# A change to a kernel

A Trainium2 kernel in raw Bass. Each change is traced through the code before it is run; then its result is given, and at the end why.

## The inputs

From the reference program:

~~~python
kernel_name = 'mk_cond_resid_d4_seqx_r4_44df15'
~~~

The reference program's inputs, by name, type and shape:

~~~text
x: float32 [8, 512, 256]
cond_1024: float32 [8, 256]
L0_cond_Wx: float32 [256, 256]
L0_cond_Wh: float32 [256, 256]
L0_cond_b: float32 [256]
L1_cond_Wx: float32 [256, 1024]
L1_cond_Wh: float32 [256, 1024]
L1_cond_b: float32 [1024]
L2_cond_w_q: float32 [256, 256]
L2_cond_b_q: float32 [256]
L2_cond_w_k: float32 [256, 256]
L2_cond_b_k: float32 [256]
L2_cond_w_v: float32 [256, 256]
L2_cond_b_v: float32 [256]
L2_cond_w_o: float32 [256, 256]
L2_cond_b_o: float32 [256]
L2_cond_w_f1: float32 [256, 1024]
L2_cond_b_f1: float32 [1024]
L2_cond_w_f2: float32 [1024, 256]
L2_cond_b_f2: float32 [256]
L2_cond_w_ada: float32 [256, 1536]
L2_cond_b_ada: float32 [1536]
L3_cond_gate_w: float32 [768, 4]
L3_cond_gate_b: float32 [4]
L3_cond_time_w: float32 [256, 8]
L3_cond_time_b: float32 [8]
L3_cond_ew1: float32 [4, 256, 1024]
L3_cond_eb1: float32 [4, 1024]
L3_cond_ew2: float32 [4, 1024, 256]
L3_cond_eb2: float32 [4, 256]
L3_cond_sw1: float32 [256, 1024]
L3_cond_sb1: float32 [1024]
L3_cond_sw2: float32 [1024, 256]
L3_cond_sb2: float32 [256]
~~~

## The kernel

This version passes the check below. Parts that the changes do not touch are left out, as marked.

~~~python
import itertools
import math
from contextlib import ExitStack
import numpy as np
import concourse.bass as bass
from concourse import mybir
fp32 = mybir.dt.float32
fp16 = mybir.dt.float16
bf16 = mybir.dt.bfloat16
u32 = mybir.dt.uint32
ALU = mybir.AluOpType
ACT = mybir.ActivationFunctionType
AX = mybir.AxisListType
P = 128
NB, T, D = 8, 512, 256
KC = D // P
CH = 16
NCH = T // CH
H, HD = 16, 16
FF = 1024
FC = FF // P
E, TOPK = 4, 2
NQ = T // P
EPS = 1e-7
MAXT = float(np.float32(1.0 - 1e-5))
ATMAX = math.atanh(MAXT)
# ... lines 27 to 31 left out
STEPS = (1 + TOPK) * FC
LEAD, HIDDEN, IN_NEXT = 3, 5, STEPS - 3
SPLIT_ACT, SPLIT_B = [(0, 0), (0, 2), (1, 0)], [(0, 1), (0, 3), (1, 1), (1, 2), (1, 3)]
class Signal:
    def __init__(self, nc, ctx, name, per=1):
        self.sem, self.per = ctx.enter_context(nc.semaphore(name)), per
    def at(self, round_, n=None):
        return self.sem, round_ * self.per + (self.per if n is None else n)
class Chain:
    def __init__(self, nc, ctx, name):
        self.sem, self.n = ctx.enter_context(nc.semaphore(name)), 0
    def link(self, ins):
        ins.then_inc(self.sem, 1)
        self.n += 1
        return ins
class Recurrence:
# ... lines 48 to 52 left out
    def __init__(self, nc, ctx, mem):
        sb = lambda n, s, d=fp32: mem.enter_context(nc.sbuf_tensor(n, s, d))
        self.banks = []
        def ps(n, w):
            self.banks.append(mem.enter_context(nc.psum_tensor(n, [P, 512], fp32))[:, :])
            return self.banks[-1][:, 0:w]
        self.XX = [sb(f"XX_{c}", [P, KC, CH * 2 * NB]) for c in range(3)]
        self.x1, self.x2 = ([sb(f"{n}_{par}", [P, KC, CH * NB]) for par in range(2)] for n in ("x1c", "x2c"))
        self.wx, self.wh = sb("wx", [P, KC, 4, D + D // 4]), sb("wh", [P, KC, 4, D + D // 4])
        self.bias = sb("bias", [P, D + D // 4])
# ... lines 63 to 70 left out
        self.sem = {n: ctx.enter_context(nc.semaphore(n)) for n in self.SIGNALS}
def recurrences(nc, R, F, Q, A, W):
    sem, LAG, SLOTS, PIECES = R.sem, R.LAG, R.SLOTS, T // 4
# ... lines 74 to 121 left out
                pe.wait_ge(sem["x1"], q + 1)
# ... lines 123 to 216 left out
                    dve.tensor_tensor(by_step(piece_of(R.x1, q)), halves(inputs(4 * q, 4))[:, :, :, 0, :], four_slots(4 * q, 0), ALU.add).then_inc(sem["x1"], 1)
# ... lines 218 to 250 left out
            act.dma_start(R.bias[:, O_R], A["bias"][:, O_R]).then_inc(sem["ld_bias"], 16)
# ... lines 252 to 269 left out
            act.dma_start(R.bias[:, 0:192], A["bias"][:, 0:192]).then_inc(sem["ld_bias"], 16)
# ... lines 271 to 353 left out
            F.stored(sp)
class Weights:
    def __init__(self, nc, ctx, A):
# ... lines 357 to 363 stand in the diff
            self.loads += self.pieces(self.of[name], A[name], shape)
        for name, width in (("bo", D), ("bf2", D), ("sb2", D)):
            self.of[name] = sb("W_" + name, [P, width])
# ... lines 367 to 372 left out
        self.vt = sb("vt", [P, NQ, H, 2 * HD])
        self.ones, self.half, self.mhalf = sb("ones_", [P, P]), sb("half", [P, 3 * H]), sb("mhalf", [P, NQ])
    @staticmethod
    def pieces(dst, src, shape):
        if len(shape) == 2 or shape[2] <= D:
            rows = 1 if shape[-1] == D else shape[1]
            return [(dst[:, k:k + rows], src[:, k:k + rows]) for k in range(0, shape[1], rows)]
        return [(dst[:, k, c:c + D], src[:, k, c:c + D]) for k in range(shape[1]) for c in range(0, shape[2], D)]
class AttentionInputs:
# ... lines 382 to 386 left out
    def __init__(self, nc, ctx, mem, A, W, x_dram, qkv_dram, ada_dram, mod_dram, last_rows):
        sb = lambda n, s: mem.enter_context(nc.sbuf_tensor(n, s, fp32))
        self.A, self.W = A, W
# ... lines 390 to 394 left out
        self.rows = sb("rows", [P, 2, D])
        self.x, self.z, self.zT = [sb(f"xr_{i}", [P, D + 1]) for i in range(2)], sb("zr", [P, D]), sb("zrT", [P, KC, P])
        self.zT_last, self.zT_first, self.s1_first = sb("zrT_last", [P, KC, P]), sb("zrT_first", [P, KC, P]), sb("s1_first", [P, 1])
        self.dump, self.qkv = sb("dumpr", [P, D]), sb("qkvr", [P, 3 * D])
        self.st6, self.mv, self.S = sb("st6r", [P, 6]), sb("mvr", [P, 2]), sb("Sr", [P, 16])
        self.minus, self.root = sb("minus", [P, 1]), sb("root", [P, 1])
        self.psA, self.psB = (mem.enter_context(nc.psum_tensor(n, [P, 512], fp32)) for n in ("psA", "psB"))
# ... lines 402 to 408 left out
    def at(self, name, chunk, n=None):
        return self.sig[name].at(chunk, n)
# ... lines 411 to 421 left out
    def load_conditioning(self, sp, j):
        cols = slice(2 * j * D, 2 * (j + 1) * D)
        for k in range(KC):
            sp.dma_start(self.wada[:, k, cols], self.A["w_ada"][:, k, cols]).then_inc(self.wada_in, 16)
    def load_products(self, sp, n):
        cols = slice(n * D, (n + 1) * D)
# ... lines 428 to 449 left out
        at = (c - self.GATHERED) * CH
# ... lines 451 to 499 left out
        at = (c - self.GATHERED) * CH
# ... lines 501 to 518 left out
        C = self.vector
# ... lines 520 to 535 left out
        C, c = self.vector, NCH - 1
# ... lines 537 to 566 left out
    def row_factors(self, dve, c):
        C, nz, s1 = self.vector, self.S[:, 8:9], self.S[:, 11:12] if c == NCH - 1 else self.S[:, 13:14]
# ... lines 569 to 575 left out
        made = dve.scalar_tensor_tensor(s1, nz, ATMAX, s1, ALU.min, ALU.mult)
# ... lines 577 to 580 left out
    def last_outputs(self, dve, which, n, banks, tile):
        c, cols = NCH - 2 + which, slice(n * D, (n + 1) * D)
# ... lines 583 to 597 left out
    def last_biased(self, pool, n, scaled):
        cols = slice(n * D, (n + 1) * D)
# ... lines 600 to 675 left out
    def vector_engine(self, dve):
        C = self.vector
        m, d, k, small, e, s1 = (self.S[:, i:i + 1] for i in (1, 5, 6, 9, 10, 13))
        def slot(i):
# ... lines 680 to 687 left out
            if i in (15, 19, 23):
                j = (i - 15) // 4
                dve.wait_ge(self.ada_ps, j + 1)
                bank, cols = (self.psB, self.psA)[j % 2], slice(j * 512, (j + 1) * 512)
# ... lines 692 to 699 left out
            for c, o in self.chunks(i):
# ... lines 701 to 717 left out
                if o in (23, 27, 31):
# ... lines 719 to 724 left out
                    cols = slice(third * D, (third + 1) * D)
                    self.raise_(dve.scalar_tensor_tensor(self.qkv[:, cols], self.psB[:, 0:D], s1, self.bqkv[:, cols], ALU.mult, ALU.add), "qkv_out")
        return slot
    def gpsimd_engine(self, pool, Q):
        W, C, S = self.W, self.gpsimd, self.S
        n, m, a, t, y, d, k, rn, nz, rstd, zz = (S[:, i:i + 1] for i in (0, 1, 2, 3, 4, 5, 6, 7, 8, 14, 15))
        half, mhalf = W.half[:, 0:1], W.mhalf[:, 0:1]
        def link(ins):
            C.link(ins)
            pool.wait_ge(C.sem, C.n)
        both = lambda out, x, z, op: link(pool.tensor_tensor(out, x, z, op))
        scaled = lambda out, x, c0, c1: link(pool.tensor_scalar(out, x, c0, c1, ALU.mult, ALU.add))
# ... lines 737 to 789 left out
class FirstHeads:
# ... lines 791 to 795 left out
        self.M, self.F, self.banks = M, F, banks
        self.scratch = mem.enter_context(nc.sbuf_tensor("squares", [P, 3 * D], fp32))
        self.sem = {n: ctx.enter_context(nc.semaphore("q_" + n)) for n in self.SIGNALS}
# ... lines 799 to 801 left out
    def at(self, name, q, back=0):
        if name in self.MADE_BY_VECTOR:
            return self.sem["vector"], 19 * q + self.MADE_BY_VECTOR[name] - back + (4 if q == NQ - 1 else 0)
        return self.sem["scalar"], 7 * q + self.MADE_BY_SCALAR[name] - back + ((2 if name == "sq" else 4) if q == NQ - 1 else 0)
# ... lines 806 to 811 left out
        q, last = divmod(c, 8)
# ... lines 813 to 823 left out
    def high(self, act, q, j):
        a, half = divmod(j, 2)
        heads = slice(half * H // 2, (half + 1) * H // 2)
# ... lines 827 to 835 left out
    def scalar_end(self, act, scaled):
        q, S = NQ - 1, self.M.S
# ... lines 838 to 857 left out
    def factors(self, dve, q, step):
# ... lines 859 to 861 left out
        made = self.at("tot", q)[1] + (0, 2, 4, 6, 7, 8)[step]
# ... lines 863 to 882 left out
    def scaled(self, dve, q, a):
        dve.wait_ge(*self.at("head_f", q))
        hf = self.hs[:, 1, q, a * H:(a + 1) * H].unsqueeze(2).to_broadcast([P, H, HD])
        dve.tensor_tensor(self.qkv[:, q, a], self.qkv[:, q, a], hf, ALU.mult).then_inc(self.sem["vector"], 1)
    def low(self, dve, q, j):
        a, half = divmod(j, 2)
        heads = slice(half * H // 2, (half + 1) * H // 2)
        dst = self.spl[:, a, q, heads].rearrange("p h (s t) d -> p h s t d", t=2)
        hi, lo = [(dst[:, :, 0, :, :], dst[:, :, 1, :, :]), (dst[:, :, :, 0, :], dst[:, :, :, 1, :])][a]
# ... lines 892 to 927 left out
    def bank(self, n):
        return self.banks[n % 4].bitcast(fp16)
    def transposes(self, pe, lo, hi):
        if lo == 0:
            pe.wait_ge(*self.at("lo", NQ - 2))
        for n in range(lo, hi):
            a, hp2 = self.parts[n]
# ... lines 935 to 941 left out
    def kept_busy(self, pe, n):
        for _ in range(n):
            pe.matmul(self.F.psA[:, :], self.F.wqkv[:, 0, 0:P], self.F.wqkv[:, 1, 0:512], start=True, stop=True)
# ... lines 945 to 956 left out
    def moved(self, copy, engine, n, raises):
        a, hp2 = self.parts[n]
        early = slice(0, (NQ - 1) * P)
        engine.wait_ge(self.sem["tr"], n + 1)
        copy(self.M.splT[:, a, 2 * hp2:2 * hp2 + 2, early], self.bank(n).rearrange("p (j t) -> p j t", j=2)[:, :, early]).then_inc(self.sem[raises], 1)
    def last_moved(self, copy, engine, a, raises):
        engine.wait_ge(self.sem["tr"], 8 + a + 1)
        copy(self.M.splT[:, a, :, (NQ - 1) * P:], self.bank(a).rearrange("p (h t) -> p h t", t=P)).then_inc(self.sem[raises], 1)
class Norm:
    def __init__(self, rows, mv, st6, squares):
        self.mv, self.st6, self.squares = mv, st6, squares
        self.X2, self.s1, self.n_, self.m_, self.t0, self.t1, self.al = (rows[:, i, :] for i in range(7))
class Stage:
# ... lines 970 to 984 stand in the diff
        self.nc, self.W, self.modrow, self.gateb = nc, W.of, W.modrow, W.gateb
        self.vt, self.ones, self.half, self.mhalf, self.I16 = W.vt, W.ones, W.half, W.mhalf, W.I16
        self.exp_scratch = sb("exp_scratch", [P, 1])
        self.big = sb("big", [P, NQ * 3 * D])
        self.qkv = self.big[:, :].rearrange("p (q a h d) -> p q a h d", q=NQ, a=3, h=H)
        self.spl, self.splT = sb("spl", [P, 2, NQ, H, 4, HD], fp16), sb("splT", [P, 2, H // 2, T], fp16)
        self.last_rows = self.spl[:, 0].rearrange("p q h s d -> p (q h s d)").bitcast(fp32)[:, 0:3 * D]
        self.acc, self.S = sb("acc", [P, 8, NQ]), sb("S", [P, 25, NQ])
# ... lines 993 to 995 left out
    def place(self, nc, mem):
        sb = lambda n, s, d=fp32: mem.enter_context(nc.sbuf_tensor(n, s, d))
        self.PS = [mem.enter_context(nc.psum_tensor(f"bank{i}", [P, 2, 512], fp32)) for i in range(4)]
        self.ada25 = sb("ada25", [P, 4, D])
        self.ew1, self.ew2 = [sb(f"ew1_{i}", [P, KC, FF]) for i in range(TOPK)], [sb(f"ew2_{i}", [P, FC, D]) for i in range(TOPK)]
        self.x3, self.x3T = sb("x3", [P, NQ, D]), sb("x3T", [P, KC, T])
        self.hidden = sb("hidden", [P, HIDDEN, T])
        self.weighted = sb("weighted", [P, NQ, D])
        self.eb2, self.eb1 = [sb(f"eb2_{i}", [P, D]) for i in range(TOPK)], sb("eb1s", [P, TOPK, FC])
        self.rows = [sb(f"x_{par}", [P, NQ, D + 1]) for par in range(2)]
        self.x, self.X2 = [t[:, :, 0:D] for t in self.rows], [t[:, :, D] for t in self.rows]
# ... lines 1007 to 1018 stand in the diff
        self.wm = sb("wm", [P, TOPK, NQ])
    def of_heads(self, name, batch, n=None):
        return self.sig[name].at(batch - 1, n)
    def bank(self, i):
        return self.PS[i // 2][:, i % 2, :]
    def sem(self, name):
        return self.sig[name].sem
# ... lines 1026 to 1033 left out
def tensor_round(pe, M, b, front, experts):
    e, bank, W, I = b - 1, M.bank, M.W, M.W["I"]
    at = lambda name, round_, n=None: M.sig[name].at(round_, n)
    def up(i):
        n, m = divmod(i, FC)
        if i == 0:
            pe.wait_ge(*at("x3T_hi", e))
            pe.wait_ge(*at("x3T_lo", e))
        if i < 2 and front:
            pe.wait_ge(*at("oT", b, i + 3))
        if i >= 2:
            pe.wait_ge(*at("hidden", e, i - 1))
        if n and m == 0:
            pe.wait_ge(*at(f"ew_in_{n - 1}", e))
        for k in range(KC):
            last = pe.matmul(bank(4 + i % 2), M.expert(n)[0][:, k, m * P:(m + 1) * P], M.x3T[:, k, :], start=k == 0, stop=k == KC - 1)
        last.then_inc(M.sem("eup"), 1)
    def down(i, e=e):
        n, m = divmod(i, FC)
        pe.wait_ge(*at("hidden", e, i + 1))
# ... lines 1054 to 1063 left out
        last.then_inc(M.sem("edown"), 1)
    def last_downs():
        for q in range(NQ):
            for i in (STEPS - 2, STEPS - 1):
                if q == 0:
                    pe.wait_ge(*at("hidden", e, i + 1))
                last = pe.matmul(M.last_bank(q), M.hidden[:, i % HIDDEN, q * P:(q + 1) * P], M.expert(TOPK)[1][:, i % FC, :], start=False, stop=i == STEPS - 1, skip_group_check=True)
            last.then_inc(M.sem("edown"), 1)
    last_three = [(i, q) for i in range(IN_NEXT, STEPS) for q in range(NQ)]
    def down_of_last(parts):
        for i, q in parts:
            n, m = divmod(i, FC)
            if q == 0:
                pe.wait_ge(*at("hidden", e - 1, i + 1))
            last = pe.matmul(M.y_bank(q), M.hidden[:, i % HIDDEN, q * P:(q + 1) * P], M.expert(n)[1][:, m, :], start=False, stop=m == FC - 1, skip_group_check=True)
            if q == NQ - 1:
                last.then_inc(M.sem("edown"), 1)
# ... lines 1081 to 1087 left out
    def transposes(src, banks, done, made, round_):
        for q in range(NQ):
            pe.wait_ge(*at(made, round_, q + 1))
            for k in range(KC):
                last = pe.transpose(bank(banks[k])[:, q * P:(q + 1) * P], src[:, q, k * P:(k + 1) * P], I[:, :])
                if q == NQ - 1:
# ... lines 1094 to 1100 stand in the diff
            last = pe.transpose(bank(k)[:, q * P:(q + 1) * P], M.z[:, q, k * P:(k + 1) * P], I[:, :])
        last.then_inc(M.sem("tT_ps"), 1)
    def gate_logits(bk):
# ... lines 1104 to 1107 left out
        last.then_inc(M.sem("logits"), 1)
    def gate_factors(bk):
        pe.wait_ge(*at("g6", e))
        pe.matmul(bank(bk)[:, 0:3 * TOPK], M.ones[0:1, :], M.g6[:, :], start=True, stop=True).then_inc(M.sem("b6_ps"), 1)
# ... lines 1112 to 1119 stand in the diff
                if q == 0 and a == 1:
                    pe.wait_ge(*M.of_heads("splT_A" if hp2 in (0, 2) else "splT_B", batch, hp2 // 2 + 1))
                for j in range(2):
# ... lines 1123 to 1127 left out
    def scores(n):
        g, kc = units[n]
        for pr in range(2):
            if n:
                pe.wait_ge(*at("exps", b, 2 * (n - 1) + pr + 1))
            elif pr == 0 and b:
                pe.wait_ge(*M.of_heads("splT_B", b))
                pe.wait_ge(*M.of_heads("splT_A", b))
            for j in range(2):
                hp, rows = 2 * g + pr, slice(64 * j, 64 * j + 64)
                last = pe.matmul(bank(2 * pr + j), M.splT[rows, 1, hp, kc * P:(kc + 1) * P], M.splT[rows, 0, hp, :], start=True, stop=True)
            last.then_inc(M.sem("scores"), 1)
    def values(n):
        g, kc = units[n]
        pe.wait_ge(*at("exps", b, 2 * n + 2))
        if n == 0:
            if b:
                pe.wait_ge(*M.of_heads("vt", b))
            if experts:
                pe.wait_ge(*at("x3T_lo", e))
                pe.wait_ge(*at("x3T_hi", e))
# ... lines 1149 to 1164 left out
    if experts and e:
        pe.wait_ge(*at("hidden", e - 1))
        transposes(M.x1, (4, 5), "x3T_ps", "x_out", e)
    if front:
# ... lines 1169 to 1171 left out
        for n, (g, kc) in enumerate(units):
# ... lines 1173 to 1183 left out
                gate_factors(7)
            values(n)
            if kc in (1, 2) and g > 0:
# ... lines 1187 to 1192 stand in the diff
            down(0)
            up(3)
        output_transposes(1)
        if experts:
            up(4)
        pe.wait_ge(*at("tT_lo", b))
        pe.wait_ge(*at("tT_hi", b))
# ... lines 1200 to 1202 left out
        last.then_inc(M.sem("wo_ps"), 1)
        if experts:
            down(1)
# ... lines 1206 to 1213 stand in the diff
            kept_busy(1)
        transposes(M.z, (0, 1), "zsT_ps", "zs", b)
        if experts:
            down(FC + 2)
    else:
# ... lines 1219 to 1225 left out
        for i in range(IN_NEXT, STEPS - 2):
            down(i)
        last_downs()
# ... lines 1229 to 1257 stand in the diff
            split_transposes(0, b + 1)
        if experts:
            steps(STEPS - 3, STEPS - 1)
        if b + 1 < NB:
            split_transposes(1, b + 1)
        if not experts:
            pe.wait_ge(*at("pq", b, 2))
# ... lines 1265 to 1267 left out
def vector_round(dve, M, b, front, experts):
    e, bank, S, acc, hs, W, z = b - 1, M.bank, M.S, M.acc, M.hs, M.W, M.z
    at = lambda name, round_, n=None: M.sig[name].at(round_, n)
    f3 = lambda t: t.rearrange("p a b -> p (a b)")
    C, Gc = M.chain, M.gate_chain
    up = lambda ins, name: ins.then_inc(M.sem(name), 1)
# ... lines 1274 to 1279 left out
    def gate_input():
        for n, (lo, hi) in enumerate(SEGS):
            if n == 0:
                dve.wait_ge(*at("x3T_lo", e))
                dve.wait_ge(*at("x3T_hi", e))
# ... lines 1285 to 1294 left out
    def gate_logits(bk):
        dve.wait_ge(*at("logits", e))
# ... lines 1297 to 1303 left out
        up(dve.tensor_reduce(G(1, 1), G(0, E), AX.X, ALU.max, negate=True), "l_max")
# ... lines 1305 to 1352 left out
    def last_outputs(e):
        dve.wait_ge(*at("y", e))
        last = e == NB - 1
        for q in range(NQ):
            if last or q == 0:
                dve.wait_ge(*at("edown", e, STEPS - 1 + q if last else None))
# ... lines 1359 to 1373 left out
    def log_norm(N, batch):
        dve.wait_ge(*at("pow2", batch, 1))
# ... lines 1376 to 1383 left out
        up(dve.scalar_tensor_tensor(N.t0, N.m_, 1.0, N.t1, ALU.add, ALU.mult), "ratio2")
# ... lines 1385 to 1398 left out
    def normalise(N, za, shift, batch):
        dve.wait_ge(*at("pow2", batch, 2))
# ... lines 1401 to 1403 left out
            up(dve.scalar_tensor_tensor(za[:, q, :], za[:, q, :], N.t1[:, q:q + 1], shift, ALU.mult, ALU.add), "z2")
    def norm_ratio(N, batch):
# ... lines 1406 to 1414 stand in the diff
        for q in range(NQ):
            dve.wait_ge(*at("w", b, NQ * nth + q + 1))
            if q:
                dve.wait_ge(C.sem, C.n)
            C.link(dve.tensor_tensor_reduce(out=M.dump_dve[:, :], in0=xa[:, q, :], in1=M.w[:, q, :], scale=1.0, scalar=0.0,
                                            op0=ALU.mult, op1=ALU.add, accum_out=acc[:, 3, q:q + 1]))
    def mobius_factors(X2, nth):
        na, ca, t0, n2, th, be, XY, Y2, den, pp, rr, t1 = (S[:, i, :] for i in (8, 9, 10, 11, 12, 13, 14, 15, 16, 17, 18, 19))
        norms = S[:, 23:25, :]
        dve.wait_ge(*at("pow_m", b, nth + 1))
# ... lines 1425 to 1429 left out
        up(dve.tensor_scalar(n2, n2, EPS, None, ALU.max), "n2")
        dve.wait_ge(*at("n2", b, nth + 1))
# ... lines 1432 to 1434 left out
        dve.wait_ge(*at("tanh", b, nth + 1))
# ... lines 1436 to 1453 left out
        up(dve.tensor_tensor(pp, pp, t0, ALU.mult), "pq")
# ... lines 1455 to 1464 left out
    def head_sums(batch, q):
        dve.wait_ge(*M.of_heads("qkv_sq", batch, q + 1))
        ins = dve.tensor_reduce(hs[:, 0, q, :], M.hsq[:, q * 768:(q + 1) * 768].rearrange("p (h d) -> p h d", d=HD), AX.X, ALU.add)
        up(ins, "hss") if q == NQ - 1 else C.link(ins)
    hf, h4 = hs[:, 1], lambda t: t.rearrange("p q (a h) -> p q a h", h=H)
    def head_totals(batch):
        dve.wait_ge(C.sem, C.n)
        dve.wait_ge(*M.of_heads("hss", batch))
        up(dve.tensor_reduce(acc[:, 4:7, :].rearrange("p a q -> p q a"), h4(hs[:, 0]), AX.X, ALU.add), "ss_h")
    def head_factors(batch):
        ht, tn, tr = hs[:, 2], S[:, 20:23, :].rearrange("p a q -> p q a"), hs[:, 3, :, 0:3]
        dve.wait_ge(*M.of_heads("pow_h", batch))
        C.link(dve.tensor_scalar(tn, tn, EPS, None, ALU.max))
        dve.wait_ge(C.sem, C.n)
        C.link(dve.reciprocal(tr, tn))
        dve.wait_ge(C.sem, C.n)
        C.link(dve.tensor_scalar(tn, tn, ATMAX, TO_HEADS, ALU.min, ALU.mult))
        dve.wait_ge(C.sem, C.n)
        C.link(dve.tensor_tensor(tn, tn, tr, ALU.mult))
        csb = tn.unsqueeze(3).to_broadcast([P, NQ, 3, H])
        dve.wait_ge(C.sem, C.n)
        dve.wait_ge(*M.of_heads("h_sqrt", batch))
        C.link(dve.tensor_tensor(h4(ht), h4(ht), csb, ALU.mult))
        dve.wait_ge(C.sem, C.n)
        C.link(dve.tensor_scalar(f3(ht), f3(ht), EPS, None, ALU.max))
        dve.wait_ge(C.sem, C.n)
        C.link(dve.reciprocal(f3(hf), f3(ht)))
        dve.wait_ge(C.sem, C.n)
        C.link(dve.scalar_tensor_tensor(f3(hf), f3(ht), ATMAX, f3(hf), ALU.min, ALU.mult))
        dve.wait_ge(C.sem, C.n)
        up(dve.tensor_tensor(h4(hf), h4(hf), csb, ALU.mult), "head_f")
    def scaled(batch, q):
        dve.wait_ge(*M.of_heads("head_f", batch))
        for a in (0, 1):
            up(dve.tensor_tensor(M.qkv[:, q, a], M.qkv[:, q, a], h4(hf)[:, q, a, :].unsqueeze(2).to_broadcast([P, H, HD]), ALU.mult), "qk")
    def low_parts(batch, q):
        for a in (0, 1):
            dst = M.spl[:, a, q].rearrange("p h (s t) d -> p h s t d", t=2)
            hi = [dst[:, :, 0, :, :], dst[:, :, :, 0, :]][a]
            lo = [dst[:, :, 1, :, :], dst[:, :, :, 1, :]][a]
            dve.wait_ge(*M.of_heads("hi", batch, 2 * q + a + 1))
            up(dve.tensor_tensor(lo, M.qkv[:, q, a].unsqueeze(2).to_broadcast([P, H, 2, HD]), hi, ALU.subtract), "lo")
    def splT_moved(batch, a, hp2):
        dve.wait_ge(*M.of_heads("splT_ps", batch, 4 * a + hp2 + 1))
        up(dve.tensor_copy(M.splT[:, a, 2 * hp2:2 * hp2 + 2, :].rearrange("p j t -> p (j t)"), bank(hp2).bitcast(fp16)), "splT_B")
# ... lines 1510 to 1551 left out
    if experts:
        dve.wait_ge(*at("x3T_ps", e, 2))
        up(dve.tensor_copy(M.x3T[:, 1, :], bank(5)), "x3T_hi")
# ... lines 1555 to 1566 left out
    if front:
# ... lines 1568 to 1591 left out
        up(dve.tensor_copy(M.zT[:, 1, :], bank(1)), "tT_hi")
        dve.wait_ge(*at("pow_o", b))
        C.link(dve.tensor_scalar(S[:, 8, :], S[:, 8, :], EPS, None, ALU.max))
        C.link(clipped_ratio(S[:, 7, :], S[:, 8, :], S[:, 9, :], C))
        dve.wait_ge(*at("wo_ps", b))
# ... lines 1597 to 1603 stand in the diff
        dve.wait_ge(C.sem, C.n)
        statistics(N, M.x1, range(NQ))
        moments(N)
        centred(N, M.x1, z, M.ada25[:, 2, :], (0, 1))
        log_norm(N, b)
        normalise(N, z, M.ada25[:, 1, :], b)
        norm_ratio(N, b)
# ... lines 1611 to 1651 stand in the diff
                dve.wait_ge(C.sem, C.n)
            up(dve.tensor_tensor(M.x1[:, q, :], M.x1[:, q, :], M.x[b % 2][:, q, :], ALU.add), "x_out")
        if heads and experts:
            for a, hp2 in SPLIT_B:
                splT_moved(b + 1, a, hp2)
def scalar_round(act, M, b, front, experts):
    e, bank, S, acc, hs, W, z = b - 1, M.bank, M.S, M.acc, M.hs, M.W, M.z
    at = lambda name, round_, n=None: M.sig[name].at(round_, n)
    up = lambda ins, name: ins.then_inc(M.sem(name), 1)
    f3 = lambda t: t.rearrange("p a b -> p (a b)")
    def hidden(*chunks):
        if not experts:
            return
        for i in chunks:
            n, m = divmod(i, FC)
            act.wait_ge(*at("eup", e, i + 1))
            if i >= HIDDEN:
                act.wait_ge(*at("edown", e, i - HIDDEN + 1))
# ... lines 1670 to 1672 left out
    def outputs(n):
        if not experts:
            return
        act.wait_ge(*at("edown", e, (n + 1) * FC))
# ... lines 1677 to 1684 left out
    def heads_squared(batch, q):
        if q == 0:
            act.wait_ge(*M.of_heads("qkv_in", batch))
        up(act.activation(M.hsq[:, q * 768:(q + 1) * 768], M.qkv[:, q].rearrange("p a h d -> p (a h d)"), ACT.Square), "qkv_sq")
    def head_roots(batch):
        act.wait_ge(*M.of_heads("hss", batch))
        up(act.activation(f3(hs[:, 2]), f3(hs[:, 0]), ACT.Sqrt), "h_sqrt")
    def high_parts(batch, q):
        for a in (0, 1):
            dst = M.spl[:, a, q].rearrange("p h (s t) d -> p h s t d", t=2)
            hi = [dst[:, :, 0, :, :], dst[:, :, :, 0, :]][a]
            act.wait_ge(*M.of_heads("qk", batch, 2 * q + a + 1))
            up(act.copy(hi, M.qkv[:, q, a].unsqueeze(2).to_broadcast([P, H, 2, HD])), "hi")
    def mobius_squares(nth, between):
        for q in range(NQ):
            act.wait_ge(*at("a", b, NQ * nth + q + 1))
            squares(z, acc[:, 1, :], 0, q, "a_sq" if q == NQ - 1 else None)
        between()
        for q in range(NQ):
            act.wait_ge(*at("w", b, NQ * nth + q + 1))
            squares(M.w, acc[:, 2, :], 4, q, "w_sq" if q == NQ - 1 else None)
    def mobius_scaled(xa, nth):
        act.wait_ge(*at("pq", b, nth + 1))
        for q in range(NQ):
            up(act.activation(z[:, q, :], xa[:, q, :], ACT.Identity, scale=S[:, 17, q:q + 1]), "xp")
    def tanh(nth):
        act.wait_ge(*at("n2", b, nth + 1))
        up(act.activation(S[:, 12, :], S[:, 11, :], ACT.Tanh), "tanh")
    def logarithm(N, batch):
        act.wait_ge(*at("ratio2", batch))
        up(act.activation(N.t1, N.t0, ACT.Ln), "log2")
    def norm_squares(N, za, batch):
        for q in range(NQ):
            act.wait_ge(*at("z2", batch, q + 1))
            squares(za, N.squares, 0, q, "squares2" if q == NQ - 1 else None)
    def splT_moved(batch, *groups):
        for a, hp2 in groups:
# ... lines 1722 to 1727 stand in the diff
    if front and b:
        act.activation(M.exp_scratch[:, :], M.mhalf[:, 0:1], ACT.Exp)
    if experts and e:
        x3T_moved()
    if front:
        for n in range(H // 4 * NQ):
# ... lines 1734 to 1740 left out
            if n == 6 and experts:
                act.wait_ge(*at("l_max", e))
                up(act.activation(M.gr[:, 16:16 + E], M.gr[:, 0:E], ACT.Exp, bias=M.gr[:, 8:9]), "l_exp")
        hidden(0)
# ... lines 1745 to 1756 stand in the diff
        hidden(11, 12)
# ... lines 1758 to 1783 stand in the diff
        tanh(1)
        if not experts:
            splT_moved(1, (1, 0), (1, 1))
        hidden(17)
        mobius_scaled(M.x1, 1)
        if not experts:
            splT_moved(1, (1, 2), (1, 3))
        hidden(18)
        outputs(1)
        hidden(19, 20)
        if experts and b + 1 < NB:
            splT_moved(b + 1, (0, 0), (0, 2))
        hidden(21, 22)
        if experts and b + 1 < NB:
            splT_moved(b + 1, (1, 0))
        hidden(23)
    else:
        hidden(0, 1)
        act.wait_ge(*at("l_max", e))
        up(act.activation(M.gr[:, 16:16 + E], M.gr[:, 0:E], ACT.Exp, bias=M.gr[:, 8:9]), "l_exp")
# ... lines 1804 to 1808 left out
def gpsimd_round(pool, M, b, front, experts):
    e, S, acc = b - 1, M.S, M.acc
    at = lambda name, round_, n=None: M.sig[name].at(round_, n)
# ... lines 1812 to 1830 left out
    def mobius_power(nth):
        pool.wait_ge(*at("w_sq", b, nth + 1))
        power(S[:, 23:25, :], acc[:, 1:3, :], two_roots, at("a_sq", b, nth + 1), "pow_m")
    def head_values(batch):
        power(S[:, 20:23, :].rearrange("p a q -> p q a"), acc[:, 4:7, :].rearrange("p a q -> p q a"),
              M.half[:, 0:3 * NQ].rearrange("p (q a) -> p q a", a=3), M.of_heads("ss_h", batch), "pow_h")
        hf4 = M.hs[:, 1].rearrange("p q (a h) -> p q a h", h=H)
# ... lines 1838 to 1843 stand in the diff
        power(S[:, 8, :], acc[:, 7, :], root, at("ss_t", b), "pow_o")
        mobius_power(0)
        norm_powers(M.norm2, b, 1)
# ... lines 1847 to 1855 left out
def sync_round(sp, M, A, b, front, experts, x_dram, qkv_dram, ada_dram, out):
    e = b - 1
    at = lambda name, round_, n=None: M.sig[name].at(round_, n)
    rows = lambda batch, lo, hi: ada_dram[batch:batch + 1, lo * D:hi * D].rearrange("o n -> (o n)").partition_broadcast(P)
# ... lines 1860 to 1863 left out
    if b + 1 < NB and b:
        sp.wait_ge(*M.of_heads("lo", b))
        sp.wait_ge(*M.of_heads("vt", b))
    if b + 1 < NB:
        load_qkv(b + 1)
    if front:
        if b:
            sp.wait_ge(*at("w", b - 1))
        sp.dma_start(flat(M.ada25[:, :, :]), rows(b, 2, 6)).then_inc(M.sem("ada25_in"), 16)
        if b:
            sp.wait_ge(*at("x_out", b - 1))
        sp.dma_start(M.rows[b % 2][:, :, :], tokens(x_dram, b)).then_inc(M.sem("x_in"), 16)
# ... lines 1876 to 1892 left out
def program(nc, A, out):
    with ExitStack() as ctx:
# ... lines 1895 to 1897 left out
        W = Weights(nc, ctx, A)
        M = Stage(nc, ctx, W)
# ... lines 1900 to 1931 left out
def kernel(**inputs):
# ... lines 1933 to 1936 left out
    L2 = lambda n: f["L2_cond_" + n]
# ... lines 1938 to 1941 left out
    rows = lambda a: a.reshape(-1, P, a.shape[-1]).transpose(1, 0, 2)
    cols = lambda a: a.reshape(-1, P).T
    token = np.arange(T).reshape(NQ, P).T
    arrays = {
# ... lines 1946 to 1949 left out
        "bias": np.repeat(np.concatenate([figo(f["L1_cond_b"]), f["L0_cond_b"].reshape(4, D // 4)], axis=1), 32, axis=0),
        "I": np.eye(P, dtype=np.float32),
# ... lines 1952 to 1959 stand in the diff
        "eb2": L3("eb2"),
        "sw1": rows(L3("sw1")), "sb1": cols(L3("sb1")), "sw2": rows(L3("sw2")), "sb2": L3("sb2"),
# ... lines 1962 to 1969 left out
~~~

## The check

Each version is built for the chip and then run in the instruction-level simulator with its race detector on. The run must end, and the outputs must be finite and agree with the reference within bounds. A version can fail by a data race, a semaphore race, a deadlock, NaN or inf, wrong values, a read of memory that it has not written, or a refusal by the build. The simulator fills memory that was never written with NaN and refuses most reads of bytes that still belong to an earlier tile.

## Change 1, to the kernel above

~~~diff
--- before.py
+++ after.py
@@ -357,7 +357,7 @@
         sb = lambda n, s, d=fp32: ctx.enter_context(nc.sbuf_tensor(n, s, d))
         self.loads, self.loaded = [], ctx.enter_context(nc.semaphore("weights_loaded"))
         self.of = {}
-        for name, shape in (("wo", [P, KC, D]), ("wf1", [P, KC, FF]), ("wf2", [P, FC, D]),
+        for name, shape in (("wo", [P, KC, D]), ("wf", [P, FC, 2 * D]),
                             ("sw1", [P, KC, FF]), ("sw2", [P, FC, D]), ("gate_w", [P, 3 * KC, E]),
                             ("bf1", [P, FC]), ("sb1", [P, FC]), ("segs", [P, 3, NQ])):
             self.of[name] = sb("W_" + name, shape)
@@ -970,15 +970,15 @@
     SIGNALS = {
         "ada25_in": 16, "x_in": 16, "qkv_in": 16, "eb_in": 64, "ew_in_0": 32, "ew_in_1": 32, "out": 16,
         "splT_ps": 8, "scores": 32, "av": 16, "O_ps": 4, "tT_ps": KC, "wo_ps": 1,
-        "zsT_ps": KC, "u_ps": FC, "ff_ps": 1, "utot_ps": 1, "x3T_ps": KC, "logits": 1, "b6_ps": 1, "eup": STEPS, "edown": STEPS,
+        "zsT_ps": KC, "gram_ps": 4, "ff_ps": NQ, "x3T_ps": KC, "logits": 1, "b6_ps": 1, "eup": STEPS, "edown": STEPS,
         "log2": 1, "squares2": 1, "a_sq": 2, "w_sq": 2, "qkv_sq": NQ, "h_sqrt": 1,
-        "hi": 2 * NQ, "splT_A": 3, "exps": 32, "tT_lo": 1, "tanh": 2, "xp": 2 * NQ, "zsT_lo": 1, "u": FC, "u_sq": FC, "x3T_lo": 1,
+        "hi": 2 * NQ, "splT_A": 3, "exps": 32, "tT_lo": 1, "tanh": 2, "xp": 2 * NQ, "zsT_lo": 1, "gram": 5, "x3T_lo": 1,
         "l_exp": 1, "hidden": STEPS, "y_act": 2 * NQ,
         "ss2": 2, "hss": 1, "ss_h": 1, "ss_o": 4, "ss_t": 1, "ss_f": 1, "ratio2": 1, "z2": NQ,
         "head_f": 1, "qk": 2 * NQ, "lo": 2 * NQ, "splT_B": 5, "oT": 4, "O": 4,
-        "o_t": 4, "tT_hi": 1, "a": 2 * NQ, "w": 2 * NQ, "n2": 2, "pq": 2, "zs": NQ, "zsT_hi": 1, "u_ss": FC - 1, "x_out": NQ, "x3T_hi": 1,
+        "o_t": 4, "tT_hi": 1, "a": 2 * NQ, "w": 2 * NQ, "n2": 2, "pq": 2, "zs": NQ, "zsT_hi": 1, "ff_bias": NQ, "x_out": NQ, "x3T_hi": 1,
         "x3_moved": 1, "gate_in": 1, "l_max": 1, "idx": 1, "g6": 1, "b6": 1, "x3_bias": NQ, "x3_out": NQ,
-        "pow2": 3, "pow_h": 1, "root_o": 4, "pow_o": 1, "pow_f": 1, "pow_m": 2, "vt": NQ, "y": 2 * NQ,
+        "pow2": 3, "pow_h": 1, "root_o": 4, "pow_o": 1, "pow_f": 1, "pow_m": 2, "vt": NQ, "y": 2 * NQ, "wide": 1,
     }
     def __init__(self, nc, ctx, W):
         sb = lambda n, s, d=fp32: ctx.enter_context(nc.sbuf_tensor(n, s, d))
@@ -1007,12 +1007,12 @@
         self.x1, self.z, self.w = sb("x1", [P, NQ, D]), sb("z", [P, NQ, D]), sb("w_", [P, NQ, D])
         self.zT = sb("zT", [P, KC, T])
         self.pexp = sb("pexp", [P, 2, 4, 512])
-        self.uT = self.pexp[:, :, :, :].rearrange("p a b c -> p (a b) c")
+        self.gram, self.ff_rows, self.bias_square = sb("gram", [P, KC, 2 * D]), sb("ff_rows", [P, 2 * D]), sb("bias_square", [P, 1])
+        self.bias_wide = self.hidden[:, 0:2, :].rearrange("p a (m w) -> p (a m) w", w=P)
         halves = [self.spl[:, a].rearrange("p q h s d -> p (q h s d)").bitcast(fp32) for a in range(2)]
         self.oT, self.O = halves[0].rearrange("p (g t) -> p g t", g=H // 4), halves[1].rearrange("p (q h d) -> p q h d", q=NQ, h=H)
         self.hsq = self.spl[:, :, :, :, :, :].rearrange("p a q h s d -> p (a q h s d)").bitcast(fp32)
-        self.dump, self.dump_dve, self.uss = sb("dump", [P, 8, D]), sb("dump_dve", [P, D]), sb("uss", [P, T])[:, :]
-        self.usq = self.splT[:, :, :, :].rearrange("p a h t -> p (a h t)").bitcast(fp32).rearrange("p (m t) -> p m t", m=FC)
+        self.dump, self.dump_dve = self.pexp[:, 0, :, :].rearrange("p j (h d) -> p (j h) d", d=D), sb("dump_dve", [P, D])
         self.norm2 = Norm(self.S, sb("mv2", [P, NQ, 2]), sb("st62", [P, NQ, 6]), self.acc[:, 0, :])
         self.gin, self.gi, self.gr = sb("gin", [P, 3, KC]), sb("gi", [P, 3, KC]), sb("gr", [1, 64])
         self.gidx, self.g6, self.b6 = sb("gidx", [1, 8], u32), sb("g6", [1, 3 * TOPK]), sb("b6", [P, 3 * TOPK])
@@ -1094,7 +1094,19 @@
                     last.then_inc(M.sem(done), 1)
     def kept_busy(n):
         for _ in range(n):
-            pe.matmul(bank(4), W["wf1"][:, 0, 0:P], W["wf1"][:, 1, 0:T], start=True, stop=True)
+            pe.matmul(bank(4), W["wf"][:, 0, 0:P], W["wf"][:, 1, :], start=True, stop=True)
+    def gram(k):
+        for m in range(FC):
+            last = pe.matmul(bank(4 + k), W["wf"][:, m, D + k * P:D + (k + 1) * P], W["wf"][:, m, :], start=m == 0, stop=m == FC - 1)
+        last.then_inc(M.sem("gram_ps"), 1)
+    def gram_of_bias():
+        pe.wait_ge(*at("wide", b))
+        for m in range(FC):
+            last = pe.matmul(bank(6), M.bias_wide[:, m, :], W["wf"][:, m, :], start=m == 0, stop=m == FC - 1)
+        last.then_inc(M.sem("gram_ps"), 1)
+        for m in range(FC):
+            last = pe.matmul(bank(7)[:, 0:1], M.bias_wide[:, m, :], W["bf1"][:, m:m + 1], start=m == 0, stop=m == FC - 1)
+        last.then_inc(M.sem("gram_ps"), 1)
     def output_transposes(k):
         pe.wait_ge(*at("o_t", b, 2 * (k + 1)))
         for q in range(NQ):
@@ -1112,8 +1124,8 @@
     def split_transposes(a, batch):
         for hp2 in range(H // 4):
             v16 = bank(hp2).bitcast(fp16)
-            if a == 0 and hp2 in (0, 2):
-                pe.wait_ge(*at("a" if hp2 else "ss_f", batch - 1))
+            if a == 0:
+                pe.wait_ge(*at("ff_bias", batch - 1, hp2 + 1))
             for q in range(NQ):
                 if hp2 == 0:
                     pe.wait_ge(*M.of_heads("lo", batch, 2 * q + a + 1))
@@ -1187,6 +1199,8 @@
                 back(g - 1, range(2 * kc - 2, 2 * kc))
         output_transposes(0)
         back(H // 4 - 1)
+        if not experts:
+            gram(0)
         if experts:
             up(1)
             up(2)
@@ -1206,8 +1220,9 @@
             steps(LEAD + 2, FC + LEAD + 2)
             up(FC + LEAD + 2)
         if not experts:
-            pe.wait_ge(*at("ratio2", b))
-            kept_busy(2)
+            gram(1)
+            gram_of_bias()
+            pe.wait_ge(*at("gram", b))
             pe.wait_ge(*at("z2", b, 1))
             kept_busy(2)
             pe.wait_ge(*at("squares2", b))
@@ -1229,29 +1244,13 @@
     if front:
         pe.wait_ge(*at("zsT_lo", b))
         pe.wait_ge(*at("zsT_hi", b))
-        def second(m):
-            pe.wait_ge(*at("u", b, m + 1))
-            for q in range(NQ):
-                last = pe.matmul(bank(2 + q // 2)[:, (q % 2) * D:(q % 2 + 1) * D], M.uT[:, m, q * P:(q + 1) * P], W["wf2"][:, m, :],
-                                 start=(m == 0 and q % 2 == 0), stop=m == FC - 1, skip_group_check=True)
-            return last
-        for m in range(FC):
-            if m >= 2:
-                pe.wait_ge(*at("u", b, m - 1))
+        for q in range(NQ):
             for k in range(KC):
-                last = pe.matmul(bank(m % 2), W["wf1"][:, k, m * P:(m + 1) * P], M.zT[:, k, :], start=k == 0, stop=k == KC - 1)
-            last.then_inc(M.sem("u_ps"), 1)
-            if m:
-                second(m - 1)
+                last = pe.matmul(bank(q), M.zT[:, k, q * P:(q + 1) * P], M.gram[:, k, :], start=k == 0, stop=k == KC - 1)
+            last.then_inc(M.sem("ff_ps"), 1)
         if experts:
             up(FC + LEAD + 3)
-        second(FC - 1).then_inc(M.sem("ff_ps"), 1)
-        if experts:
             down(FC + 3)
-        pe.wait_ge(*at("u_ss", b))
-        for q in range(NQ):
-            last = pe.matmul(bank(0)[:, q:q + 1], M.uss[:, q * P:(q + 1) * P], M.ones[:, 0:1], start=q == 0, stop=True, skip_group_check=True)
-        last.then_inc(M.sem("utot_ps"), 1)
         if experts:
             steps(FC + LEAD + 4, STEPS - 3)
         if b + 1 < NB:
@@ -1406,9 +1405,9 @@
         dve.wait_ge(*at("pow2", batch, 3))
         C.link(dve.tensor_scalar(N.n_, N.n_, EPS, None, ALU.max))
         C.link(clipped_ratio(N.s1, N.n_, N.t0, C))
-    def mobius_products(banks, bias, gate, xa, nth):
-        for q in range(NQ):
-            up(dve.scalar_tensor_tensor(z[:, q, :], bank(banks[q // 2])[:, (q % 2) * D:(q % 2 + 1) * D], S[:, 7, q:q + 1], bias[:, :], ALU.mult, ALU.add), "a")
+    def mobius_products(made, bias, gate, xa, nth):
+        for q in range(NQ):
+            up(dve.scalar_tensor_tensor(z[:, q, :], made(q), S[:, 7, q:q + 1], bias[:, :], ALU.mult, ALU.add), "a")
         for q in range(NQ):
             dve.wait_ge(*at("a", b, NQ * nth + q + 1))
             up(dve.tensor_tensor(M.w[:, q, :], z[:, q, :], gate, ALU.mult), "w")
@@ -1597,7 +1596,7 @@
         dve.wait_ge(*at("ada25_in", b))
         dve.wait_ge(*at("x_in", b))
         dve.wait_ge(C.sem, C.n)
-        mobius_products((2, 3), W["bo"], M.ada25[:, 0, :], M.x[b % 2], 0)
+        mobius_products(lambda q: bank(2 + q // 2)[:, (q % 2) * D:(q % 2 + 1) * D], W["bo"], M.ada25[:, 0, :], M.x[b % 2], 0)
         mobius_factors(M.X2[b % 2], 0)
         mobius_sum(0)
         N = M.norm2
@@ -1611,41 +1610,52 @@
         dve.wait_ge(C.sem, C.n)
         for q in range(NQ):
             up(dve.tensor_scalar(z[:, q, :], z[:, q, :], N.s1[:, q:q + 1], None, ALU.mult), "zs")
+        if not experts:
+            dve.wait_ge(*at("gram", b))
+        for q in range(NQ):
+            dve.wait_ge(*at("zs", b, q + 1))
+            if q:
+                dve.wait_ge(C.sem, C.n)
+            C.link(dve.tensor_tensor_reduce(out=M.dump_dve[:, :], in0=z[:, q, :], in1=M.ff_rows[:, D:], scale=1.0, scalar=M.bias_square[:, :],
+                                            op0=ALU.mult, op1=ALU.add, accum_out=S[:, 9, q:q + 1]))
         dve.wait_ge(*at("zsT_ps", b, 2))
         up(dve.tensor_copy(M.zT[:, 1, :], bank(1)), "zsT_hi")
     if front:
         heads = b + 1 < NB
+        def linear_outputs(q):
+            dve.wait_ge(*at("ff_ps", b, q + 1))
+            dve.wait_ge(C.sem, C.n)
+            C.link(dve.tensor_tensor_reduce(out=M.dump_dve[:, :], in0=z[:, q, :], in1=bank(q)[:, D:], scale=1.0, scalar=S[:, 9, q:q + 1],
+                                            op0=ALU.mult, op1=ALU.add, accum_out=acc[:, 7, q:q + 1]))
+            up(dve.tensor_tensor(M.w[:, q, :], bank(q)[:, 0:D], M.ff_rows[:, 0:D], ALU.add), "ff_bias")
         if heads:
             head_sums(b + 1, 0)
             head_sums(b + 1, 1)
-        for m in range(1, FC):
-            dve.wait_ge(*at("u_sq", b, m + 1))
-            if m > 1:
-                dve.wait_ge(*at("u_ss", b, m - 1))
-            up(dve.tensor_tensor(M.uss, M.usq[:, 0, :] if m == 1 else M.uss, M.usq[:, m, :], ALU.add), "u_ss")
-            if heads and m == 1:
-                head_sums(b + 1, 2)
-                head_sums(b + 1, 3)
-                head_totals(b + 1)
-            if heads and m == 3:
-                head_factors(b + 1)
-            if heads and m >= 4:
-                scaled(b + 1, m - 4)
-            if heads and m >= 5:
-                low_parts(b + 1, m - 5)
-        if heads and experts:
-            low_parts(b + 1, NQ - 1)
-        dve.wait_ge(*at("utot_ps", b))
-        up(dve.tensor_copy(acc[:, 7, :], bank(0)[:, 0:NQ]), "ss_f")
-        if heads and not experts:
-            low_parts(b + 1, NQ - 1)
+        linear_outputs(0)
+        linear_outputs(1)
+        if heads:
+            head_sums(b + 1, 2)
+            head_sums(b + 1, 3)
+            head_totals(b + 1)
+        linear_outputs(2)
+        linear_outputs(3)
+        dve.wait_ge(C.sem, C.n)
+        up(dve.tensor_scalar(acc[:, 7, :], acc[:, 7, :], 0.0, None, ALU.max), "ss_f")
+        if heads:
+            head_factors(b + 1)
         dve.wait_ge(*at("pow_f", b))
         C.link(dve.tensor_scalar(S[:, 8, :], S[:, 8, :], EPS, None, ALU.max))
         C.link(clipped_ratio(S[:, 7, :], S[:, 8, :], S[:, 9, :], C))
-        dve.wait_ge(*at("ff_ps", b))
-        dve.wait_ge(C.sem, C.n)
-        mobius_products((2, 3), W["bf2"], M.ada25[:, 3, :], M.x1, 1)
+        dve.wait_ge(*at("ff_bias", b))
+        dve.wait_ge(C.sem, C.n)
+        mobius_products(lambda q: M.w[:, q, :], W["bf2"], M.ada25[:, 3, :], M.x1, 1)
+        if heads:
+            for q in range(NQ):
+                scaled(b + 1, q)
         mobius_factors(M.norm2.X2, 1)
+        if heads:
+            for q in range(NQ):
+                low_parts(b + 1, q)
         mobius_sum(1)
         for q in range(NQ):
             if q == 0:
@@ -1722,6 +1732,14 @@
             if batch == 1 or (a, hp2) not in SPLIT_B:
                 act.wait_ge(*M.of_heads("splT_ps", batch, 4 * a + hp2 + 1))
                 up(act.copy(M.splT[:, a, 2 * hp2:2 * hp2 + 2, :].rearrange("p j t -> p (j t)"), bank(hp2).bitcast(fp16)), "splT_B" if (a, hp2) in SPLIT_B else "splT_A")
+    def gram_moved(k):
+        act.wait_ge(*at("gram_ps", b, k + 1))
+        up(act.copy(M.gram[:, k, :], bank(4 + k)), "gram")
+    def bias_rows_moved():
+        act.wait_ge(*at("gram_ps", b, 4))
+        up(act.copy(M.ff_rows[:, 0:D], bank(6)[:, 0:D]), "gram")
+        up(act.activation(M.ff_rows[:, D:], bank(6)[:, D:], ACT.Identity, scale=2.0), "gram")
+        up(act.copy(M.bias_square[:, :], bank(7)[:, 0:1]), "gram")
     def x3T_moved():
         act.wait_ge(*at("x3T_ps", e, 1))
         up(act.copy(M.x3T[:, 0, :], bank(4)), "x3T_lo")
@@ -1745,12 +1763,18 @@
         act.wait_ge(*at("tT_ps", b, 1))
         up(act.copy(M.zT[:, 0, :], bank(0)), "tT_lo")
         hidden(1, 2, 3, 4)
+        if not experts:
+            gram_moved(0)
         mobius_squares(0, lambda: None)
         hidden(5, 6)
         tanh(0)
+        if not experts:
+            gram_moved(1)
         mobius_scaled(M.x[b % 2], 0)
         hidden(7, 8)
         logarithm(M.norm2, b)
+        if not experts:
+            bias_rows_moved()
         hidden(9, 10)
         norm_squares(M.norm2, z, b)
         outputs(0)
@@ -1758,26 +1782,18 @@
         act.wait_ge(*at("zsT_ps", b, 1))
         up(act.copy(M.zT[:, 0, :], bank(0)), "zsT_lo")
         hidden(13)
-        for m in range(FC):
-            act.wait_ge(*at("u_ps", b, m + 1))
-            up(act.activation(M.uT[:, m, :], bank(m % 2), ACT.Identity, bias=W["bf1"][:, m:m + 1]), "u")
-            act.wait_ge(*at("u", b, m + 1))
-            up(act.activation(M.usq[:, m, :], M.uT[:, m, :], ACT.Square), "u_sq")
-            if b + 1 < NB:
-                if m < 2:
-                    heads_squared(b + 1, 2 * m)
-                    heads_squared(b + 1, 2 * m + 1)
-                if m == 2:
-                    head_roots(b + 1)
-                    act.activation(M.exp_scratch[:, :], M.mhalf[:, 0:1], ACT.Gelu_apprx_tanh)
-                if m >= 5:
-                    high_parts(b + 1, m - 5)
         if b + 1 < NB:
-            high_parts(b + 1, NQ - 1)
+            for q in range(NQ):
+                heads_squared(b + 1, q)
+            head_roots(b + 1)
+            act.activation(M.exp_scratch[:, :], M.mhalf[:, 0:1], ACT.Gelu_apprx_tanh)
         hidden(14)
         if not experts:
             splT_moved(1, (0, 0))
         mobius_squares(1, lambda: hidden(15))
+        if b + 1 < NB:
+            for q in range(NQ):
+                high_parts(b + 1, q)
         if not experts:
             splT_moved(1, (0, 1), (0, 2), (0, 3))
         hidden(16)
@@ -1838,6 +1854,8 @@
         pool.wait_ge(*M.of_heads("head_f", batch))
         for q in range(NQ):
             pool.tensor_tensor(M.vt[:, q, :, 0:HD], M.qkv[:, q, 2], hf4[:, q, 2, :].unsqueeze(2).to_broadcast([P, H, HD]), ALU.mult).then_inc(M.sem("vt"), 1)
+    if front and not experts:
+        pool.tensor_copy(M.bias_wide, M.W["bf1"][:, :].unsqueeze(2).to_broadcast([P, FC, P])).then_inc(M.sem("wide"), 1)
     if front:
         for g in range(H // 4):
             power(M.hs[:, 2, :, 4 * g:4 * g + 4], M.hs[:, 0, :, 4 * g:4 * g + 4], M.half[:, 0:4 * NQ].rearrange("p (q h) -> p q h", h=4), at("ss_o", b, g + 1), "root_o")
@@ -1952,8 +1970,8 @@
         "segs": np.stack([(token >= lo) & (token < hi) for lo, hi in SEGS], axis=1).astype(np.float32),
         "wqkv": rows(np.concatenate([L2("w_q"), L2("w_k"), L2("w_v")], axis=1)),
         "bqkv": np.concatenate([L2("b_q"), L2("b_k"), L2("b_v")]),
-        "wo": rows(L2("w_o")), "bo": L2("b_o"), "wf1": rows(L2("w_f1")), "bf1": cols(L2("b_f1")),
-        "wf2": rows(L2("w_f2")), "bf2": L2("b_f2"), "w_ada": rows(L2("w_ada")), "b_ada": L2("b_ada"),
+        "wo": rows(L2("w_o")), "bo": L2("b_o"), "wf": np.concatenate([rows(L2("w_f2")), rows(L2("w_f1").T)], axis=-1), "bf1": cols(L2("b_f1")),
+        "bf2": L2("b_f2"), "w_ada": rows(L2("w_ada")), "b_ada": L2("b_ada"),
         "gate_w": rows(L3("gate_w")), "gate_b": L3("gate_b")[None, :], "time_w": rows(L3("time_w")), "time_b": L3("time_b"),
         "ew1": np.stack([rows(L3("ew1")[e]) for e in range(E)]), "ew2": np.stack([rows(L3("ew2")[e]) for e in range(E)]),
         "eb1": np.stack([cols(L3("eb1")[e]) for e in range(E)], axis=1), "eb1d": np.stack([cols(L3("eb1")[e]) for e in range(E)]),
~~~

### Trace

1. The diff, hunk by hunk.
- `Weights`: `wf1` and `wf2` become one `wf` [P, 8, 512].
- `SIGNALS`: drops `u_ps`, `utot_ps`, `u`, `u_sq`, `u_ss`; adds `gram_ps` 4, `gram` 5, `ff_bias` 4, `wide` 1; `ff_ps` becomes 4.
- `place`: adds `gram`, `ff_rows`, `bias_square`; `bias_wide` views `hidden[:, 0:2]`; `dump` views `pexp[:, 0]`; `uT`, `usq`, `uss` go.
- PE: `gram` in banks 4, 5; `gram_of_bias` in banks 6, 7; the feed-forward product in banks 0-3; `split_transposes` waits on `ff_bias`.
- Vector: `mobius_products` takes a function; new reductions into `S[:, 9]` and `acc[:, 7]`; `scaled` and `low_parts` move later.
- ACT: new copies of the gram banks; the u loop goes; `heads_squared`, `head_roots`, `high_parts` are regrouped, `high_parts` after `mobius_squares(1, ...)`.
- Pool: writes `bias_wide`. Host: packs `wf`.

2. Weights. `pieces` for [P, 8, 512] has `shape[2]` 512 > 256, so 8 x 2 = 16 loads. Before: `wf1` gave 2 x 4 = 8 and `wf2` gave 8, also 16. The bytes are unchanged too: 16384 per partition. The load total agrees.

3. Algebra. `gram(k)` contracts the ff chunks of W1-transposed against [W2 | W1-transposed], so `gram` is W1[W2 | W1^T]. `bias_wide` repeats b1 over 128 columns, so bank 6 is b1[W2 | W1^T] on every row and bank 7 column 0 is b1.b1. `ff_rows[:, D:]` is doubled by `scale=2.0`. Then `S[:, 9]` + z.(zW1W1^T) is the squared norm of zW1 + b1, and `ff_bias` is (zW1 + b1)W2. The old path used `ACT.Identity`, hence was linear. Values agree.

4. Shapes and aliases. `hidden[:, 0:2, :]` is [P, 2, 512], split to [P, 8, 128], matching FC = 8. `pexp[:, 0]` is [P, 4, 512], split to [P, 8, 256], as the old `dump`. Could a square overwrite exponentials that PE still reads? `mobius_squares(0)` waits on `a`, made after `wo_ps`, which PE raises after its `values` products. The next round's exps follow `tanh(1)`, whose `n2` follows `pow_m`, which waits on `w_sq` and `a_sq`. That alias closes on the printed uses.

5. PSUM. `ff` writes bank q after `zsT_lo` and `zsT_hi`, so banks 0 and 1 are evacuated; banks 2 and 3 were read before `a`, earlier than `zs`. `linear_outputs(q)` reads bank q after `ff_ps` q + 1, while PE is in a later bank. Each new vector instruction has at most one PSUM tensor input, as the Trainium skill's PSUM page requires. `kept_busy` rewrites bank 4 only after `gram` reaches 5. The waits inside `back` are left out, so the release of bank 4 before `gram(0)` rests on unprinted lines.

6. Pool. `bias_wide` is copied from `bf1` at the start of round 0. Which wait covers the load of `bf1` on this engine is left out. `wide` is raised once and PE waits for it before reading `bias_wide`.

7. New semaphore counts in round 0. `gram_ps`: `gram(0)` 1, `gram(1)` 2, bias 3 and 4. ACT waits 1, 2, 4 and raises `gram` 1 + 1 + 3 = 5. PE issues `gram(1)` and `gram_of_bias` after the wo product; ACT's `gram_moved(1)` follows `tanh(0)`, whose inputs come from wo. There is no cycle there.

8. ACT's order at the end of round 0. Here b = 0, `front` is true and `experts` is false, and all `hidden` calls return at once. The stream after `zsT_lo` is:
 - `heads_squared(1, 0..3)`, `head_roots(1)`, the Gelu activation;
 - `splT_moved(1, (0, 0))`;
 - `mobius_squares(1, ...)`;
 - `high_parts(1, 0..3)`;
 - `splT_moved(1, (0, 1), (0, 2), (0, 3))`.

 Does `splT_moved(1, (0, 0))` need anything issued later in this stream? Since `batch == 1`, it executes `act.wait_ge(*M.of_heads("splT_ps", batch, 4 * a + hp2 + 1))`, that is `splT_ps` >= 0 * 8 + 1 = 1.

9. Who raises `splT_ps` for batch 1? PE's `split_transposes(0, 1)`. For `hp2` = 0 it waits `ff_bias` 1, then for each q `pe.wait_ge(*M.of_heads("lo", batch, 2 * q + a + 1))`, which is `lo` >= 1, 3, 5, 7. The first `ff_bias` can come: DVE makes it in `linear_outputs(0)`. The `lo` count is raised by DVE in `low_parts(1, q)`: `dve.wait_ge(*M.of_heads("hi", batch, 2 * q + a + 1))`, then `up(..., "lo")`. So `lo` = 1 needs `hi` >= 1.

10. Who raises `hi`? Only `high_parts`, by `up(act.copy(hi, ...), "hi")` on ACT. For batch 1 its only printed call is `high_parts(b + 1, q)` in round 0, now placed after `mobius_squares(1, ...)`, itself after `splT_moved(1, (0, 0))`. Could `FirstHeads` have raised either count? It prepares batch 0 and has its own semaphores, named `"q_" + n`; its `at` uses `self.sem["vector"]` and `self.sem["scalar"]`. So in round 0 `hi` stands at 0, and `lo` at 0.

11. Can ACT pass its wait and issue `high_parts` first? The Trainium skill's PSUM page calls the ScalarE queue strict FIFO, and this raw stream has the wait ahead of the copies. The removed loop issued `high_parts(b + 1, m - 5)` for m = 5..7, then `high_parts(b + 1, NQ - 1)`, all before `splT_moved(1, (0, 0))`. That order broke the cycle; the new one makes it.

12. The other engines at that moment. DVE passes `mobius_products(..., 1)`, raising `a` and `w` to 8, and issues `scaled(1, q)`. It then enters `mobius_factors`, waiting for `pow_m` 2. Pool's `mobius_power` waits for `w_sq` 2, due from ACT's `mobius_squares(1)`, also behind the stuck wait. PE stands at `lo` >= 1. So ACT waits for PE, PE for DVE's `low_parts`, and DVE for ACT, by two routes: `pow_m` and `hi`.

13. Would later rounds do the same? With experts, the `splT_moved` calls stand after `hidden(19, 20)` and `hidden(21, 22)`, behind `high_parts`, and would be served. Only round 0 takes the early call, and every run passes through it.

14. Ranking. The cycle of steps 8 to 12 is certain on every schedule and comes late in round 0. What could precede it rests on left-out lines: Pool's wait for `bf1` and the bank 4 release. One further doubt is the builder's handling of an AP as the `scalar` of `tensor_tensor_reduce`; the Trainium skill does not say, though [P, 1] scalars are ordinary vector operands. The forecast is a hang in round 0, with ACT stopped at `splT_ps` >= 1.

Verdict before the run: it deadlocks (chance of passing: 3 in 100).

### Result

The version deadlocked.

~~~text
DeadlockException: Deadlock detected!
simulate(): machine quiescent with 59 timeline(s) still parked — deadlock:
  core 0 I-39568: parked on SemWait { wait: SyncWait { sync_type: semaphore, id: 150, ant_name: Some("s_lo"), wait_mode: sem_ge_imm, wait_value: Some(1), wait_reg: None }, receive_overhead_ns: 29 }
  core 0 I-39590: pa
~~~

## Trying a fix

Steps 8 to 12 found it: the message's `s_lo` wait for 1 is `split_transposes`; its second entry is cut. The repair needs `high_parts` before every batch-1 `splT_moved`, and also `tanh(1)` before them: `mobius_factors` waits for `tanh` 2 ahead of `low_parts`, closing a second cycle.

~~~diff
--- before.py
+++ after.py
@@ -1789,15 +1789,12 @@
             act.activation(M.exp_scratch[:, :], M.mhalf[:, 0:1], ACT.Gelu_apprx_tanh)
         hidden(14)
-        if not experts:
-            splT_moved(1, (0, 0))
         mobius_squares(1, lambda: hidden(15))
         if b + 1 < NB:
             for q in range(NQ):
                 high_parts(b + 1, q)
-        if not experts:
-            splT_moved(1, (0, 1), (0, 2), (0, 3))
         hidden(16)
         tanh(1)
         if not experts:
+            splT_moved(1, (0, 0), (0, 1), (0, 2), (0, 3))
             splT_moved(1, (1, 0), (1, 1))
         hidden(17)
~~~

ACT now issues the squares, `high_parts` and `tanh(1)` before any copy that waits for `splT_ps`. DVE can leave `mobius_factors` and raise `lo` before `mobius_sum(1)` needs `xp`, so neither cycle remains. The copies keep their order and counts, 3 for `splT_A` and 5 for `splT_B`. What the hang may have hidden is a race or a wrong value in later rounds, where the Pool order and some bank uses rest on left-out lines. Chance of passing: 80 in 100.

The patched version passed the check.

The pass confirms that the new ACT order ends the hang in the simulator; it was not run on a chip. It does not prove each move alone: that `tanh(1)` must precede the (0, 0) to (0, 3) copies rests on the code. The patch cures the fault and adds no order beyond need, since no copy it delays could have run earlier. The change stays whole, and no other printed place needs mending.

## Why change 1 failed

A wait cannot be met when the count it asks for depends, directly or through other engines, on an instruction behind it in the same in-order stream. The rule comes from the code's wait order and the strict FIFO queue of step 11. Before the change, ACT issued `high_parts`, and DVE `low_parts`, ahead of these waits, so neither `splT_moved` nor `mobius_factors` stood in the way. A chip would hang on the same waits (not run).

The trace in hindsight. The forecast of a hang in round 0 was right, and steps 8 to 12 decided it and hold. Step 12 named two routes back to ACT; the wait for `tanh` 2 in `mobius_factors` is a third, which would have stayed had only the (0, 0) copy been moved. The bank 4 release in step 5 and the wait for the `bf1` load in step 6 rested on left-out lines. The patched version leaves both as they were and passes, which settles them for the simulator only. The `scalar` operand doubt in step 14 falls away too: the build accepted it.

To carry over. When a producer such as `high_parts` is moved later in one engine's in-order stream, check every wait it now stands behind, in the first-round branch too, and follow each wait through the other engines back to that producer. Do the same for a consumer such as `low_parts` that moves behind new waits.
